# A change to a kernel

A Trainium2 kernel in raw Bass. Each change is traced through the code before it is run; then its result is given, and at the end why.

## The inputs

From the reference program:

~~~python
kernel_name = 'mk_xattn_ffn_d4_seqx_r4_33b433'
~~~

The reference program's inputs, by name, type and shape:

~~~text
x: float32 [2, 1024, 256]
ctx_1024: float32 [2, 77, 256]
mask_BxS2_bk0: bool [2, 77]
mask_BxS2_bf0: bool [2, 77]
mask_BxSxS2_bk0: bool [2, 1024, 77]
L0_xattn_ln_x_w: float32 [256]
L0_xattn_ln_x_b: float32 [256]
L0_xattn_ln_l_w: float32 [256]
L0_xattn_ln_l_b: float32 [256]
L0_xattn_Wq: float32 [256, 512]
L0_xattn_Wkv: float32 [256, 1024]
L0_xattn_q_scale: float32 [64]
L0_xattn_k_scale: float32 [64]
L0_xattn_Wo: float32 [512, 256]
L0_xattn_ln_o_w: float32 [256]
L0_xattn_ln_o_b: float32 [256]
L0_ffn_Wg: float32 [256, 8]
L0_ffn_W1: float32 [8, 256, 512]
L0_ffn_W2: float32 [8, 512, 256]
L1_xattn_Wq: float32 [256, 256]
L1_xattn_bq: float32 [256]
L1_xattn_Wk: float32 [256, 256]
L1_xattn_bk: float32 [256]
L1_xattn_Wv: float32 [256, 256]
L1_xattn_bv: float32 [256]
L1_xattn_Wo: float32 [256, 256]
L1_xattn_bo: float32 [256]
L1_ffn_ln1_g: float32 [256]
L1_ffn_ln1_b: float32 [256]
L1_ffn_w_qkv: float32 [256, 768]
L1_ffn_b_qkv: float32 [768]
L1_ffn_w_o: float32 [256, 256]
L1_ffn_b_o: float32 [256]
L1_ffn_ln2_g: float32 [256]
L1_ffn_ln2_b: float32 [256]
L1_ffn_gate_w: float32 [256, 8]
L1_ffn_gate_b: float32 [8]
L1_ffn_W1: float32 [8, 256, 1024]
L1_ffn_b1: float32 [8, 1024]
L1_ffn_W2: float32 [8, 1024, 256]
L1_ffn_b2: float32 [8, 256]
L2_xattn_Wq: float32 [256, 256]
L2_xattn_Wkv: float32 [512, 256]
L2_xattn_Wo: float32 [256, 256]
L2_xattn_nbias: float32 [1]
L2_ffn_gate_w: float32 [8, 256]
L2_ffn_gate_b: float32 [8]
L2_ffn_w1: float32 [8, 256, 1024]
L2_ffn_b1: float32 [8, 1024]
L2_ffn_w2: float32 [8, 1024, 256]
L2_ffn_b2: float32 [8, 256]
L3_xattn_Wq: float32 [256, 256]
L3_xattn_Wkv: float32 [512, 256]
L3_ffn_w_gate: float32 [704, 256]
L3_ffn_w_up: float32 [704, 256]
L3_ffn_w_down: float32 [256, 704]
~~~

## The kernel

This version passes the check below. Parts that the changes do not touch are left out, as marked.

~~~python
from contextlib import ExitStack
import numpy as np
import concourse.bass as bass
from concourse import mybir
ALU = mybir.AluOpType
ACT = mybir.ActivationFunctionType
AX = mybir.AxisListType
F32 = mybir.dt.float32
F32R = mybir.dt.float32r
BF16 = mybir.dt.bfloat16
I32 = mybir.dt.int32
U32 = mybir.dt.uint32
U8 = mybir.dt.uint8
P = 128
B, S, D = 2, 1024, 256
T = B * S
NT = T // P
BT = S // P
DC = D // P
KV = 77
# ... lines 21 to 38 left out
        done = self.stack.__exit__(*exc)
        Stage.retired = Stage.retired + self.semaphores
        return done
    def sb(self, name, shape, dt=F32):
        return self.stack.enter_context(self.nc.sbuf_tensor(f"{self.name}_{name}", shape, dt))
# ... lines 44 to 119 left out
def layer_norm(nc, core, name, rows_out=None, second_eps=None, gain=None, shift=None,
               source=None):
# ... lines 122 to 228 left out
def cross_attention(nc, core, name, wq, wk, wv, transposed, wo=None, bq=None, bk=None, bv=None, bo=None,
                    key_mask=None, pair_mask=None, nbias=None):
    soft = pair_mask is None
    SC = HD16 ** -0.5
    PARTS = B * DC
    QUAD = 4
    SIDE = P // QUAD
    QUADS = 2 * PARTS
    STEPS = 2 * QUADS
# ... lines 238 to 240 left out
    with Stage(nc, name) as st:
# ... lines 242 to 250 left out
        qT = st.sb("qT", [P, PARTS, S])
        probs = st.sb("probs", [KV, 2, QUAD, 512])
        sums = st.sb("sums", [P, 2, 2, 512])
# ... lines 254 to 257 left out
        if soft:
            q16 = st.sb("q16", [P, PARTS, S], BF16)
            k16 = st.sb("k16", [P, PARTS, 2, KV], BF16)
            one_row = st.sb("one_row", [P, 2])
            minus_max = st.sb("minus_max", [P, NT, BLOCK])
            q_half = st.sb("q_half", [P, 2, S])
        else:
            positive = st.sb("positive", [KV, 2, 2, 512])
            barred = st.sb("barred", [P, NT, KV])
            barredT = st.sb("barredT", [KV, B, S], BF16)
# ... lines 268 to 321 left out
        def _(pool):
# ... lines 323 to 331 left out
            for n in range(2 * PARTS):
                m, g = n // DC, n % DC
                part, x = DC * (m * 512 // S) + g, m * 512 % S
                pool.wait_ge(q_copied, n + 1)
                pool.tensor_copy(q16[:, part, x:x + 512], qT[:, part, x:x + 512]).then_inc(narrowed, 1)
        @block.tensor
        def _(pe):
# ... lines 339 to 359 left out
            def queries(m):
                for g in range(DC):
# ... lines 362 to 364 left out
                    elif n < 4:
# ... lines 366 to 372 left out
            def peak(job):
# ... lines 374 to 378 left out
                for g in range(DC):
                    for r in (2 * two, 2 * two + 1):
                        rows = slice(SIDE * r, SIDE * (r + 1))
                        done = pe.matmul(banks[:, 4 + r, 2 * g * KV:2 * (g + 1) * KV],
                                         q16[rows, DC * b + g, s * P:(s + 1) * P],
                                         k16[rows, DC * b + g, :, :], start=True, stop=(key_mask is None),
                                         tile_position=(SIDE * r, 0))
                        if key_mask is not None:
                            done = pe.matmul(banks[:, 4 + r, 2 * g * KV:2 * (g + 1) * KV], ones16[rows, :],
                                             mask_rows[rows, b, 0:2, :], start=False, stop=True,
                                             tile_position=(SIDE * r, 0))
# ... lines 390 to 420 left out
            def score(t):
# ... lines 422 to 425 left out
                for two in range(2):
                    if t:
                        pe.wait_ge(probs_done if soft else score_read, 2 * (t - 1) + two + 1)
                    for r in (2 * two, 2 * two + 1):
                        rows = slice(SIDE * r, SIDE * (r + 1))
                        now = q_half[rows, quad % 2, x:x + 512] if soft else qT[rows, part, x:x + 512]
                        done = pe.matmul(banks[0:KV, r, :], k_half[rows, odd, part, :], now, start=True, stop=soft,
                                         tile_position=(SIDE * r, 0))
# ... lines 434 to 441 left out
            def value(t):
# ... lines 443 to 446 left out
                for r, n in enumerate(heads_of(quad)):
                    done = pe.matmul(sums_ps[r * SIDE:(r + 1) * SIDE, t % 2, :], v_wide[:, n, :],
                                     probs[:, t % 2, r, :], start=True, stop=True, tile_position=(0, r * SIDE))
# ... lines 450 to 462 left out
            for t in range(STEPS):
# ... lines 464 to 466 left out
                if t % 2 == 0 and t + 2 < STEPS and soft:
# ... lines 468 to 470 left out
            value(STEPS - 1)
# ... lines 472 to 494 left out
        def _(act):
# ... lines 496 to 506 left out
            for n in range(2 * PARTS):
                m, g = n // DC, n % DC
                part, x = DC * (m * 512 // S) + g, m * 512 % S
# ... lines 510 to 521 left out
            for t in range(STEPS):
# ... lines 523 to 541 left out
            copy(STEPS - 1)
# ... lines 543 to 550 left out
        def _(dve):
# ... lines 552 to 557 left out
            after(dve.tensor_reduce(parity[:], core.head_mask[:].rearrange("p (r x) -> p x r", x=2), AX.X, ALU.add))
            if soft:
                after(dve.tensor_reduce(one_row[:], core.ident[:].rearrange("p (r x c) -> p c x r", x=2, c=HD16)[:, 0, :, :],
                                        AX.X, ALU.add))
# ... lines 562 to 575 left out
            for x in range(2):
                if soft:
                    after(dve.tensor_scalar(k16[:, :, x, :], kT[:], parity[:, x:x + 1], None, ALU.mult))
# ... lines 579 to 596 left out
            if soft:
                dve.wait_ge(cleared, 5 if key_mask is not None else 3)
                for job in range(JOBS):
# ... lines 600 to 602 left out
                    dve.tensor_reduce(goal[:, 2 * two:2 * two + 2, :],
                                      banks[:, 4 + 2 * two:6 + 2 * two, 0:QUAD * KV].rearrange(
                                          "p r (n k) -> p r n k", k=KV), AX.X, ALU.max,
# ... lines 606 to 637 left out
            for t in range(STEPS):
                if t % 2 == 0 and t + 2 < STEPS and soft:
# ... lines 640 to 666 left out
def gate(nc, core, name, routing, w, transposed, bias, kind, probs_out=None):
    SIDE = P // 4
    with Stage(nc, name) as st:
# ... lines 670 to 690 left out
        def chain(eng, sem, at=0):
            count = [at]
# ... lines 693 to 712 left out
        def _(pe):
# ... lines 714 to 720 left out
            for c in range(DC):
                for q in range(4):
                    done = pe.matmul(logitsT_ps[q * SIDE:(q + 1) * SIDE, :], w_sb[:, c, :],
                                     core.xT[:, c, q * 512:(q + 1) * 512], start=(c == 0), stop=(c == DC - 1),
                                     tile_position=(0, q * SIDE))
# ... lines 726 to 741 left out
        def _(dve):
# ... lines 743 to 755 left out
            if kind != "pair_softmax":
                after(dve.tensor_reduce(pick[:], score[:], AX.X, ALU.max))
# ... lines 758 to 760 left out
                after(dve.tensor_reduce(pick[:], work[:], AX.X, ALU.add))
# ... lines 762 to 766 left out
            for k in range(2):
                top_k = top[:, k, :].unsqueeze(2).to_broadcast(wide)
                after(dve.tensor_reduce(top[:, k, :], score[:], AX.X, ALU.max))
                after(dve.tensor_tensor(work[:], score[:], top_k, ALU.is_equal))
                after(dve.tensor_tensor(work[:], work[:], offset[:], ALU.mult))
                after(dve.tensor_reduce(pick[:], work[:], AX.X, ALU.min))
# ... lines 773 to 783 left out
def choose_for_experts(nc, core, name, probs, chosen):
    CAP = T // E
    BITS = 30
    with Stage(nc, name) as st:
# ... lines 788 to 833 left out
        def _(dve):
            STEPS = 4
# ... lines 836 to 841 left out
            with dve.Fori(0, BITS) as k:
                now = bit[:, bass.ds(k, 1)].to_broadcast([P, E])
                dve.tensor_tensor(candidate[:], least[:], now, ALU.bitwise_or).then_inc(step, 1)
                dve.wait_ge(step, STEPS * k + 1)
                dve.tensor_tensor(reached[:], probs[:], candidate[:].bitcast(F32).unsqueeze(1).to_broadcast([P, NT, E]),
                                  ALU.is_ge).then_inc(step, 1)
                dve.wait_ge(step, STEPS * k + 2)
                dve.tensor_reduce(of_partition[:], reached[:].rearrange("p t e -> p e t"), AX.X,
                                  ALU.add).then_inc(summed, 1)
                dve.wait_ge(counted, k + 1)
                dve.scalar_tensor_tensor(out=enough[:], in0=count_ps[:, 0:E], scalar=float(CAP), in1=now,
                                         op0=ALU.is_ge, op1=ALU.mult).then_inc(step, 1)
                dve.wait_ge(step, STEPS * k + 3)
                dve.tensor_tensor(least[:], least[:], enough[:], ALU.bitwise_or).then_inc(step, 1)
                dve.wait_ge(step, STEPS * k + 4)
            dve.sem_inc(least_ready, 1)
            dve.wait_ge(least_turned, 1)
            dve.tensor_copy(smallest_sb[:], least_ps[:, 0:1]).then_inc(step, 1)
            n = STEPS * BITS + 1
            dve.wait_ge(step, n)
            smallest = smallest_sb[:, 0:1]
            dve.tensor_scalar(rank[:], probsT[:], smallest, None, ALU.is_gt, ALU.add,
                              accum_out=count[:]).then_inc(step, 1)
            dve.tensor_scalar(hit[:], probsT[:], smallest, None, ALU.is_equal).then_inc(step, 1)
            dve.wait_ge(step, n + 2)
            dve.tensor_scalar(rest[:], count[:], -1.0, float(CAP), ALU.mult, ALU.add).then_inc(step, 1)
            dve.tensor_tensor_scan(rank[:], hit[:], zeros[:], 0.0, ALU.add, ALU.add).then_inc(step, 1)
            dve.wait_ge(step, n + 4)
            dve.scalar_tensor_tensor(out=hit[:], in0=rank[:], scalar=rest[:, 0:1], in1=hit[:], op0=ALU.is_le,
                                     op1=ALU.mult).then_inc(step, 1)
            dve.wait_ge(step, n + 5)
            dve.scalar_tensor_tensor(out=hit[:], in0=probsT[:], scalar=smallest, in1=hit[:], op0=ALU.is_gt,
                                     op1=ALU.add).then_inc(found, 1)
            dve.wait_ge(back_done, 1)
            dve.tensor_copy(chosen[:], back).then_inc(chosen_done, 1)
            dve.wait_ge(chosen_done, 1)
def pick_expert(nc, name, probs, chosen, routing):
    wide = [P, NT, E]
    with Stage(nc, name) as st:
        score = st.sb("score", wide)
        offset = st.sb("offset", wide)
        work = st.sb("work", wide)
        top = routing.top[:, 0, :]
        free = st.sb("free", [P, NT])
        offset_done, step = st.sem("offset_done"), st.sem("step")
        block = st.block()
        @block.gpsimd
        def _(pool):
            pool.iota(offset[:], pattern=[[0, NT], [1, E]], base=-E, channel_multiplier=0,
                      allow_small_or_imprecise_dtypes=True).then_inc(offset_done, 1)
        @block.vector
        def _(dve):
            n = 0
            def after(ins):
                nonlocal n
                ins.then_inc(step, 1)
                n += 1
                dve.wait_ge(step, n)
            def over_experts(x):
                return x[:].unsqueeze(2).to_broadcast(wide)
            after(dve.tensor_reduce(free[:], chosen[:], AX.X, ALU.max))
            after(dve.tensor_scalar(free[:], free[:], -1.0, 1.0, ALU.mult, ALU.add))
            after(dve.tensor_tensor(chosen[:], chosen[:], over_experts(free), ALU.add))
            after(dve.tensor_scalar(work[:], chosen[:], 2.0, -2.0, ALU.mult, ALU.add))
            after(dve.tensor_tensor(score[:], probs[:], work[:], ALU.add))
            after(dve.tensor_reduce(top, score[:], AX.X, ALU.max))
            after(dve.tensor_tensor(work[:], score[:], top.unsqueeze(2).to_broadcast(wide), ALU.is_equal))
            dve.wait_ge(offset_done, 1)
            after(dve.tensor_tensor(work[:], work[:], offset[:], ALU.mult))
            after(dve.tensor_reduce(free[:], work[:], AX.X, ALU.min))
            after(dve.tensor_tensor(routing.hot[:, 0, :, :], offset[:], over_experts(free), ALU.is_equal))
class HeadSpec:
    def __init__(self, heads, width, keys, scale, dtype, peak_rows, peak_row, split, q_units):
        self.heads, self.width, self.keys, self.scale, self.dtype = heads, width, keys, scale, dtype
        self.peak_rows, self.peak_row, self.split = peak_rows, peak_row, split
        self.n = B * heads
        self.chunks = -(-keys // P)
        self.q_units = q_units
        self.unit = S // q_units
        self.units = self.chunks * q_units
    def chunk_rows(self, c):
        return min(P, self.keys - c * P)
def pair_attention(nc, core, name, spec, qT, kT, q16, k16, mask_bias, values):
    HW, KEYS, CHUNKS, SC = spec.width, spec.keys, spec.chunks, spec.scale
    WC = spec.heads // 2
    PAIRS = B * WC
# ... lines 928 to 949 stand in the diff
    for t in range(STEPS + 4):
# ... lines 951 to 959 stand in the diff
    for t in range(-1, STEPS + 4):
        for item in work_at[t]:
            number[item] = count
            reader = "scalar" if item[0] == WEIGH else "vector"
            seen[reader] += 1
            reads.append((reader, seen[reader]))
            count += 1
# ... lines 967 to 973 stand in the diff
        probs = st.sb("probs", [P, SLOTS_OF_PROBS, 2, 512])
        by_vector, by_pool = (core.xT[:, x, :].rearrange("p (v r s) -> p v r s", v=2, r=2) for x in range(2))
        weights = st.sb("weights", [P, 512])
        compact = st.sb("compact", [P, 2, 2, 4])
        inverse = st.sb("inverse", [P, 2, 2, 4])
        spread = st.sb("spread", [P, 2, 512])
        weights_dram = nc.dram_tensor(f"{name}_inverse_rows", [2, 2, 512], F32, kind="Internal").ap()
        score_ps = st.ps("score_ps", [P, 2, 2, 512])
        sums_ps = st.ps("sums_ps", [P, 512])
        shared_ps = st.ps("shared_ps", [P, BANKS, 512])
        high_ones = st.sem("high_ones")
        prepared, ones_done = st.sem("prepared"), st.sem("ones_done")
        shared_done, shared_read, weights_copied = st.sem("shared_done"), st.sem("shared_read"), st.sem("weights_copied")
        minus_ready, high_done, max_ready = st.sem("minus_ready"), st.sem("high_done"), st.sem("max_ready")
        max_loaded = [st.sem(f"max_loaded{u}") for u in range(2)]
        score_done, exp_done, value_done = st.sem("score_done"), st.sem("exp_done"), st.sem("value_done")
        vector_added, pool_added = st.sem("vector_added"), st.sem("pool_added")
        sums_copied, compact_loaded = st.sem("sums_copied"), st.sem("compact_loaded")
        inverted, stored = st.sem("inverted"), st.sem("stored")
        spread_loaded = [st.sem(f"spread_loaded{u}") for u in range(2)]
        scaled = st.sem("scaled")
        block = st.block()
        def queries(t):
            g, half, _ = parts(t)
            b, c = place(g)
            return c, slice(b * S + half * 512, b * S + (half + 1) * 512)
        @block.sync
        def _(sp):
            def load_max(g):
                sp.wait_ge(max_ready, g + 1)
                for r in range(2):
                    for part in range(2):
                        row = HW * r + part
                        sp.dma_start(max_rows[row:row + 1, g % 2, :].bitcast(F32),
                                     max_parts[r * BT:(r + 1) * BT, part, :].bitcast(F32)).then_inc(max_loaded[g % 2], 16)
            def invert(w):
                v = w % 2
                sp.wait_ge(weights_copied, w + 1)
                for r in range(2):
                    sp.dma_start(compact[:, v, r, :], weights[HW * r:HW * r + 1, :]).then_inc(compact_loaded, 16)
                sp.wait_ge(inverted, w + 1)
                if w >= 2:
                    sp.wait_ge(spread_loaded[v], 32 * (w // 2))
                sp.dma_start(weights_dram[v, :, :].rearrange("r (p j) -> p r j", j=4), inverse[:, v, :, :]).then_inc(stored, 16)
                sp.wait_ge(stored, 16 * (w + 1))
                if w >= 2:
                    sp.wait_ge(scaled, w - 1)
                for r in range(2):
                    sp.dma_start(spread[HW * r:HW * (r + 1), v, :],
                                 weights_dram[v, r:r + 1, :].to_broadcast([HW, 512])).then_inc(spread_loaded[v], 16)
            sp.wait_ge(prepared, 2)
            for t in range(-1, STEPS + 4):
                for item in work_at[t]:
                    if item[0] == TURN:
                        load_max(item[1])
                    elif item[0] == WEIGH:
                        invert(item[1])
        @block.gpsimd
        def _(pool):
            pool.memset(ones[:], 1.0).then_inc(ones_done, 1)
            def add(t):
                g, half, c = parts(t)
                w = HALVES * g + half
                i = BY_POOL.index(c)
                pool.wait_ge(exp_done, t + 1)
                total = by_pool[:, w % 2, :, :]
                if i == 1:
                    if w >= 2:
                        pool.wait_ge(vector_added, VECTOR_ADDS * (w - 1))
                    first = probs[:, (t - c + BY_POOL[0]) % SLOTS_OF_PROBS, :, :]
                else:
                    pool.wait_ge(pool_added, POOL_ADDS * w + i - 1)
                    first = total
                pool.tensor_tensor(total, first, probs[:, t % SLOTS_OF_PROBS, :, :], ALU.add).then_inc(pool_added, 1)
            def scale(w):
                v = w % 2
                c, to = queries(w * CHUNKS)
                pool.wait_ge(spread_loaded[v], 32 * (w // 2 + 1))
                pool.wait_ge(sums_copied, w + 1)
                pool.tensor_tensor(qT[:, c, to], qT[:, c, to], spread[:, v, :], ALU.mult).then_inc(scaled, 1)
            for t in range(STEPS):
                g, half, c = parts(t)
                if c in BY_POOL[1:]:
                    add(t)
                if c == 7 and t >= CHUNKS:
                    scale(t // CHUNKS - 1)
            scale(HALVES * PAIRS - 1)
            pool.wait_ge(scaled, HALVES * PAIRS)
        @block.tensor
        def _(pe):
            def free(used):
                if used >= BANKS:
                    reader, n = reads[used - BANKS]
                    pe.wait_ge(weights_copied if reader == "scalar" else shared_read, n)
            def share(item):
                used = number[item]
                bank = shared_ps[:, used % BANKS, :]
                free(used)
                if item[0] == PEAK:
# ... lines 1073 to 1080 stand in the diff
                    pe.transpose(bank[0:2 * BT, 0:P], minus_max[:], core.ident[:]).then_inc(shared_done, 1)
                else:
                    w = item[1]
                    pe.wait_ge(vector_added, VECTOR_ADDS * (w + 1))
                    for r in range(2):
                        done = pe.matmul(bank[HW * r:HW * (r + 1), :], ones[:, 0:HW], by_vector[:, w % 2, r, :],
                                         start=True, stop=True, tile_position=(0, HW * r))
                    done.then_inc(shared_done, 1)
            def score(t):
                g, half, chunk = parts(t)
                b, c = place(g)
                rows = spec.chunk_rows(chunk)
                if t % PER == 0:
                    pe.wait_ge(max_loaded[g % 2], 64 * (g // 2 + 1))
                if t >= 2:
                    pe.wait_ge(exp_done, t - 1)
                for r in range(2):
                    of = slice(HW * r, HW * (r + 1))
                    pe.matmul(score_ps[0:rows, t % 2, r, :], ones2[of, 0:rows], max_rows[of, g % 2, half * 512:(half + 1) * 512],
                              start=True, stop=False, tile_position=(HW * r, 0))
                for r in range(2):
                    of = slice(HW * r, HW * (r + 1))
                    done = pe.matmul(score_ps[0:rows, t % 2, r, :], kT[of, c, b, chunk * P:chunk * P + rows],
                                     qT[of, c, queries(t)[1]], start=False, stop=True, tile_position=(HW * r, 0))
                done.then_inc(score_done, 1)
            def value(t):
                g, half, chunk = parts(t)
                b, c = place(g)
                rows = spec.chunk_rows(chunk)
                pe.wait_ge(exp_done, t + 1)
                if chunk == 0 and t:
                    pe.wait_ge(sums_copied, t // CHUNKS)
                for r in range(2):
                    done = pe.matmul(sums_ps[HW * r:HW * (r + 1), :], values[0:rows, b * spec.heads + 2 * c + r, chunk, :],
                                     probs[0:rows, t % SLOTS_OF_PROBS, r, :], start=(chunk == 0), stop=(chunk == CHUNKS - 1),
                                     tile_position=(0, HW * r))
                done.then_inc(value_done, 1)
            pe.wait_ge(ones_done, 1)
            pe.wait_ge(prepared, 2)
            for item in work_at[-1]:
                share(item)
            for t in range(STEPS):
                score(t)
                for item in work_at[t]:
                    share(item)
                if t:
                    value(t - 1)
            value(STEPS - 1)
            for t in range(STEPS, STEPS + 4):
                for item in work_at[t]:
                    share(item)
        @block.scalar
        def _(act):
            def copy(w):
                act.wait_ge(value_done, CHUNKS * (w + 1))
                c, to = queries(w * CHUNKS)
                act.activation(qT[:, c, to], sums_ps[:], ACT.Copy).then_inc(sums_copied, 1)
            def take(item):
                w, used = item[1], number[item]
                act.wait_ge(shared_done, used + 1)
                if w:
                    act.wait_ge(compact_loaded, 32 * w)
                act.activation(weights[:], shared_ps[:, used % BANKS, :], ACT.Copy).then_inc(weights_copied, 1)
            act.wait_ge(prepared, 2)
            for t in range(STEPS + 4):
                if t < STEPS:
                    g, half, chunk = parts(t)
                    rows = spec.chunk_rows(chunk)
                    act.wait_ge(score_done, t + 1)
                    if t >= SLOTS_OF_PROBS:
                        past = t - SLOTS_OF_PROBS
                        w, c = past // CHUNKS, past % CHUNKS
                        act.wait_ge(value_done, past + 1)
                        if c in BY_POOL:
                            act.wait_ge(pool_added, POOL_ADDS * w + max(BY_POOL.index(c), 1))
                        else:
                            act.wait_ge(vector_added, VECTOR_ADDS * w + max(BY_VECTOR.index(c), 1))
                    if chunk == CHUNKS - 1:
                        act.activation(probs[0:rows, t % SLOTS_OF_PROBS, :, :], score_ps[0:rows, t % 2, :, :], ACT.Exp,
                                       scale=SC, bias=mask_bias[0:rows, place(g)[0]:place(g)[0] + 1]).then_inc(exp_done, 1)
                    else:
                        act.activation(probs[:, t % SLOTS_OF_PROBS, :, :], score_ps[:, t % 2, :, :], ACT.Exp,
                                       scale=SC).then_inc(exp_done, 1)
                if t % CHUNKS == 0 and t:
                    copy(t // CHUNKS - 1)
                for item in work_at[t]:
                    if item[0] == WEIGH:
                        take(item)
        @block.vector
        def _(dve):
            def take(item):
                used = number[item]
                bank = shared_ps[:, used % BANKS, :]
                n = reads[used][1]
                if item[0] == PEAK:
                    _, g, s, x, r = item
# ... lines 1177 to 1184 stand in the diff
                        dve.tensor_reduce(minus_max[:], part_max[:, g % 2, :, :, :].rearrange("p r s x -> p (r s) x"),
                                          AX.X, ALU.max, negate=True).then_inc(minus_ready, 1)
                else:
                    g = item[1]
                    rows = bank[0:2 * BT, 0:P]
                    dve.wait_ge(shared_done, used + 1)
                    if g:
                        dve.wait_ge(max_loaded[(g - 1) % 2], 64 * ((g - 1) // 2 + 1))
                    if g >= 2:
                        dve.wait_ge(score_done, PER * (g - 1))
                    dve.tensor_copy(max_parts[:, 0, :], rows).then_inc(high_done, 1)
                    dve.wait_ge(high_done, g + 1)
                    dve.tensor_tensor(max_parts[:, 1, :], rows, max_parts[:, 0, :].bitcast(F32),
                                      ALU.subtract).then_inc(shared_read, 1)
                    dve.wait_ge(shared_read, n)
                    dve.sem_inc(max_ready, 1)
            def add(t):
                g, half, c = parts(t)
                w = HALVES * g + half
                i = BY_VECTOR.index(c)
                rows = spec.chunk_rows(c)
                dve.wait_ge(exp_done, t + 1)
                total = by_vector[0:rows, w % 2, :, :]
                if i == 1:
                    if w >= 2:
                        dve.wait_ge(shared_done, number[WEIGH, w - 2] + 1)
                    first = probs[0:rows, (t - c + BY_VECTOR[0]) % SLOTS_OF_PROBS, :, :]
                else:
                    dve.wait_ge(vector_added, VECTOR_ADDS * w + i - 1)
                    first = total
                dve.tensor_tensor(total, first, probs[0:rows, t % SLOTS_OF_PROBS, :, :], ALU.add).then_inc(vector_added, 1)
            def merge(w):
                dve.wait_ge(pool_added, POOL_ADDS * (w + 1))
                dve.wait_ge(vector_added, VECTOR_ADDS * w + VECTOR_ADDS - 1)
                total = by_vector[:, w % 2, :, :]
                dve.tensor_tensor(total, total, by_pool[:, w % 2, :, :], ALU.add).then_inc(vector_added, 1)
            def invert(w):
                dve.wait_ge(compact_loaded, 32 * (w + 1))
                if w >= 2:
                    dve.wait_ge(stored, 16 * (w - 1))
                dve.reciprocal(inverse[:, w % 2, :, :], compact[:, w % 2, :, :]).then_inc(inverted, 1)
            dve.memset(max_rows[:].bitcast(F32), 0.0).then_inc(prepared, 1)
            dve.memset(ones2[:].bitcast(F32), 0.0).then_inc(high_ones, 1)
            dve.wait_ge(high_ones, 1)
            for r in range(2):
                dve.memset(ones2[HW * r:HW * r + 2, :].bitcast(F32), 1.0).then_inc(high_ones, 1)
            dve.wait_ge(high_ones, 3)
            dve.sem_inc(prepared, 1)
            for item in work_at[-1]:
                take(item)
            for t in range(STEPS + 4):
                for item in work_at[t]:
                    if item[0] != WEIGH:
                        take(item)
                if 1 <= t <= STEPS and (t - 1) % CHUNKS in BY_VECTOR[1:]:
                    add(t - 1)
                w = t // CHUNKS - 1
                if t % CHUNKS == 2 and 0 <= w:
                    merge(w)
                if t % CHUNKS == 6 and 0 <= w and t < STEPS:
                    invert(w)
            invert(HALVES * PAIRS - 1)
QUAD = 4
def quad_attention(nc, core, name, q_dram, k_dram, values, q_narrow, k_narrow, out):
    W1 = HD16 + 1
    SIDE = P // QUAD
    SC = HD16 ** -0.5
    HALVES = S // 512
    PER = HALVES * BT
    GROUPS = B * H16 // QUAD
    STEPS = GROUPS * PER
    RING, SLOTS_OF_PROBS = 3, 3
    HL = 4 * HD16
    PEAKS = BT * HALVES * 2
    AHEAD = PEAKS + 8
    PEAK, TURN, FOLD = "peak", "turn", "fold"
    def place(g):
        b, c, x = g // 4, g // 2 % 2, g % 2
        return b, c, x
    def heads_of(g):
        b, c, x = place(g)
        return [b * H16 + GH * c + 2 * r + x for r in range(QUAD)]
    work_at = {t: [] for t in range(-1, STEPS + 1)}
    for m in range(GROUPS * PEAKS):
        g, s, x, pair = m // PEAKS, m % PEAKS // 4, m % 4 // 2, m % 2
        work_at[-1 if m < AHEAD else (m - AHEAD) // 2].append((PEAK, g, s, x, pair))
    for g in range(GROUPS):
        work_at[PER * (g - 1) + PER - (AHEAD - PEAKS) // 2 if g else -1].append((TURN, g))
        work_at[min(PER * (g + 1) + 2, STEPS)].append((FOLD, g))
    number, count = {}, 0
    for t in range(-1, STEPS + 1):
        for item in work_at[t]:
            number[item] = count
            count += 1
    with Stage(nc, name) as st:
        q = st.sb("q", [HL + 2, 2, QUAD, S], F32R)
        k = st.sb("k", [HL + 2, 2, QUAD, S], F32R)
        part_max = st.sb("part_max", [P, 2, QUAD, BT, HALVES])
# ... lines 1283 to 1285 left out
        sums = st.sb("sums", [P, HALVES, 512])
# ... lines 1287 to 1293 left out
        shared_done, shared_read = st.sem("shared_done"), st.sem("shared_read")
# ... lines 1295 to 1300 left out
        def _(sp):
            def load(g):
                u = g % 2
                n = heads_of(g)
                if g >= 2:
                    sp.wait_ge(score_done, QUAD * PER * (g - 1))
# ... lines 1307 to 1325 left out
        def _(pe):
            def share(item):
                used = number[item]
                two = shared_ps[:, used % 2, :, :]
                if used >= 2:
                    pe.wait_ge(shared_read, used - 1)
                if item[0] == PEAK:
                    _, g, s, x, pair = item
                    b, c, odd = place(g)
                    for i in range(2):
                        r = 2 * pair + i
                        rows = slice(32 * r, 32 * (r + 1))
                        at = b * S + s * P
                        done = pe.matmul(two[:, i, :], q_narrow[rows, c, at:at + P],
                                         k_narrow[rows, odd, c, b * S + x * 512:b * S + (x + 1) * 512],
                                         start=True, stop=True, tile_position=(32 * r, 0))
                elif item[0] == TURN:
# ... lines 1343 to 1349 left out
                done.then_inc(shared_done, 1)
            def score(t, r):
                g, half, c = t // PER, t % PER // BT, t % BT
                u = g % 2
                if t % PER == 0 and r == 0:
# ... lines 1355 to 1361 left out
            def value(t):
                g, c = t // PER, t % BT
# ... lines 1364 to 1366 left out
                for r, n in enumerate(heads_of(g)):
                    done = pe.matmul(sums_ps[r * SIDE:(r + 1) * SIDE, :], values[:, n, c, :],
                                     probs[:, t % SLOTS_OF_PROBS, r, :], start=(c == 0), stop=(c == BT - 1),
                                     tile_position=(0, r * SIDE))
                done.then_inc(value_done, 1)
            pe.wait_ge(ones_done, 1)
            for item in work_at[-1]:
                share(item)
            for t in range(STEPS):
                items = work_at[t]
# ... lines 1377 to 1384 left out
            value(STEPS - 1)
            for item in work_at[STEPS]:
                share(item)
        @block.scalar
        def _(act):
            def copy(part):
                act.wait_ge(value_done, BT * (part + 1))
                if part >= HALVES:
                    act.wait_ge(shared_done, number[FOLD, part // HALVES - 1] + 1)
                act.activation(sums[:, part % HALVES, :], sums_ps[:], ACT.Copy).then_inc(sums_copied, 1)
            for t in range(STEPS):
# ... lines 1396 to 1404 left out
            copy(STEPS // BT - 1)
        @block.vector
        def _(dve):
            def take(item):
                used = number[item]
                two = shared_ps[:, used % 2, :, :]
                dve.wait_ge(shared_done, used + 1)
                if item[0] == PEAK:
# ... lines 1413 to 1415 left out
                    dve.tensor_reduce(part_max[:, g % 2, 2 * pair:2 * pair + 2, s, x], two, AX.X,
                                      ALU.max).then_inc(shared_read, 1)
                    if (s, x, pair) == (BT - 1, HALVES - 1, 1):
                        dve.wait_ge(shared_read, used + 1)
                        dve.tensor_reduce(minus_max[:], part_max[:, g % 2, :, :, :].rearrange("p r s x -> p (r s) x"), AX.X,
                                          ALU.max, negate=True).then_inc(minus_ready, 1)
                elif item[0] == TURN:
# ... lines 1423 to 1428 left out
                    dve.tensor_tensor(max_rows[:, 1, :], rows, max_rows[:, 0, :].bitcast(F32),
                                      ALU.subtract).then_inc(shared_read, 1)
                    dve.wait_ge(shared_read, used + 1)
                    dve.sem_inc(max_ready, 1)
                else:
# ... lines 1434 to 1436 left out
                    if g:
                        dve.wait_ge(shared_read, number[FOLD, g - 1] + 1)
# ... lines 1439 to 1442 left out
                    dve.tensor_tensor(rows[:, :, :, odd, :], turned[:, :, :, 0:HD16],
                                      rsum[:].unsqueeze(3).to_broadcast([P, BT, QUAD, HD16]),
                                      ALU.mult).then_inc(shared_read, 1)
            dve.memset(k[HL:HL + 2, :, :, :].bitcast(F32), 1.0).then_inc(ones_done, 1)
            for t in range(-1, STEPS + 1):
                for item in work_at[t]:
                    take(item)
            dve.wait_ge(shared_read, count)
def output_normed(nc, core, name, outT, wo, gain, shift, chunks):
    GROUP = 4
    GROUPS = NT // GROUP
    with Stage(nc, name) as st:
# ... lines 1455 to 1457 left out
        rows = st.sb("rows", [P, NT, D])
# ... lines 1459 to 1489 left out
        def _(act):
            act.wait_ge(eps_done, 1)
            def roots(g):
                of = slice(g * GROUP, (g + 1) * GROUP)
# ... lines 1494 to 1502 left out
        def _(dve):
# ... lines 1504 to 1512 left out
            def apply(g):
                of = slice(g * GROUP, (g + 1) * GROUP)
# ... lines 1515 to 1533 left out
def output_rows(nc, core, name, spec, heads_out, wo, bo, target, norm=None, whole_rows=None):
# ... lines 1535 to 1546 left out
        rows = st.sb("rows", [P, NT if norm is not None else 1, D])
# ... lines 1548 to 1641 left out
def project_split(nc, core, name, w_qkv, b_qkv, q_dram, k_dram, values, q_narrow, k_narrow):
    QB = T // 512
    with Stage(nc, name) as st:
# ... lines 1645 to 1720 left out
        def _(dve):
            dve.tensor_reduce(parity[:], core.head_mask[:].rearrange("p (r x) -> p x r", x=2), AX.X,
# ... lines 1723 to 1742 left out
def project_normed(nc, core, name, spec, ctx, ln_w, ln_b, wq, wkv, q_scale, k_scale, mask, qT, kT, q16, k16,
                   mask_bias, values):
    HN, HW = spec.heads, spec.width
    W = HN * HW
    WC = W // P
    KEYS = spec.keys
    with Stage(nc, name) as st:
# ... lines 1750 to 1780 left out
        jobs += [(1, b, S, KV) for b in range(B)]
        v_jobs = [(t // BT, t % BT * P, P) for t in range(NT)] + [(b, S, KV) for b in range(B)]
        NJ = len(jobs)
        def source(b, x, rows):
            return [ctxT[:, c, b, :] if x == S else core.xT[:, c, b * S + x:b * S + x + rows] for c in range(DC)]
        @block.sync
        def _(sp):
# ... lines 1788 to 1792 left out
            for r in range(P // HW):
                sp.dma_start(scale_col[r * HW:(r + 1) * HW, 0:1], q_scale.rearrange("(p o) -> p o", o=1)).then_inc(loaded, 16)
                sp.dma_start(scale_col[r * HW:(r + 1) * HW, 1:2], k_scale.rearrange("(p o) -> p o", o=1)).then_inc(loaded, 16)
# ... lines 1796 to 1799 left out
        def _(pool):
            for i, (kind, b, x, rows) in enumerate(jobs[0:2 * NT]):
                pool.wait_ge(copied, i + 1)
                if kind:
                    pool.tensor_copy(k16[:, :, b, x:x + rows], kT[:, :, b, x:x + rows]).then_inc(narrowed, 1)
                else:
                    pool.tensor_copy(q16[:, :, b * S + x:b * S + x + rows], qT[:, :, b * S + x:b * S + x + rows]).then_inc(narrowed, 1)
            pool.wait_ge(narrowed, 2 * NT)
        n_loaded = 16 * (6 + B + 2 * (P // HW))
        @block.tensor
        def _(pe):
# ... lines 1811 to 1826 left out
            for i, (kind, b, x, rows) in enumerate(jobs):
                if x == S:
# ... lines 1829 to 1848 left out
        def _(act):
# ... lines 1850 to 1859 left out
            def copy(i):
                kind, b, x, rows = jobs[i]
                act.wait_ge(turned, i + 1)
                dst = kT[:, :, b, x:x + rows] if kind else qT[:, :, b * S + x:b * S + x + rows]
# ... lines 1864 to 1878 left out
        def _(dve):
# ... lines 1880 to 1904 left out
            def scale(i):
# ... lines 1906 to 1914 left out
                dve.tensor_tensor(unit[0:rows, i % 2, :].rearrange("p (h w) -> p h w", w=HW),
                                  row_ps[0:rows, i % 4, 0:W].rearrange("p (h w) -> p h w", w=HW),
                                  length[0:rows, i % 4, :].unsqueeze(2).to_broadcast([rows, HN, HW]),
                                  ALU.mult).then_inc(unit_done, 1)
            for i, (kind, b, x, rows) in enumerate(jobs):
                dve.wait_ge(squared, i + 1)
                dve.tensor_reduce(length[0:rows, i % 4, :], square[0:rows, i % 2, :].rearrange(
                    "p (h w) -> p h w", w=HW), AX.X, ALU.add).then_inc(summed, 1)
# ... lines 1923 to 1925 left out
            for i, (b, x, rows) in enumerate(v_jobs):
                dve.wait_ge(v_done, i + 1)
                dve.tensor_copy(values[0:rows, b * HN:(b + 1) * HN, x // P, 0:HW],
                                v_ps[0:rows, i % 2, 0:W].rearrange("p (h w) -> p h w", w=HW)).then_inc(v_copied, 1)
# ... lines 1930 to 1932 left out
            for b in range(B):
                if b:
                    dve.wait_ge(substituted, 3 * b)
                dve.tensor_tensor(filled[:], kT[:, :, b, S:KEYS], valid[:, b, :].unsqueeze(1).to_broadcast([P, WC, KV]),
# ... lines 1937 to 1940 left out
                dve.tensor_tensor(k16[:, :, b, S:KEYS], filled[:], from_first[:], ALU.add).then_inc(substituted, 1)
# ... lines 1942 to 1951 left out
def fp4_scale(dve, after, src, s, rows):
    after(dve.tensor_reduce(s.peak[0:rows, :], fp4_blocks(src), AX.X, ALU.max, apply_absolute_value=True))
# ... lines 1954 to 1975 left out
def fp4_weights(nc, core, name, rows_in, w_gate, w_up, w_down, gateT, upT, downT, I):
# ... lines 1977 to 1979 left out
    with Stage(nc, name) as st:
# ... lines 1981 to 1990 left out
        def _(pool):
# ... lines 1992 to 1998 left out
            for t in range(0, NT, TILES):
                part = slice(t * D, (t + TILES) * D)
# ... lines 2001 to 2071 left out
def fp4_ffn(nc, core, name, gateT, upT, downT, I):
    IC = -(-I // P)
    HI = I // 2
    with Stage(nc, name) as st:
# ... lines 2076 to 2148 left out
        def _(pe):
# ... lines 2150 to 2163 left out
            def body(t, u, i):
                pe.wait_ge(x_placed[u], 16 * (i + 1))
                at_least(pe, h_done, t)
                for w, bank in ((gateT, gate_ps), (upT, up_ps)):
                    for a in range(2):
                        for c in range(DC):
                            done = pe.matmul(bank[:, a, 0:HI], xqT[:, u, c, :], w[:, c, a * HI:(a + 1) * HI],
# ... lines 2171 to 2198 left out
        self.sb = stage.sb("w2", [P, E, F // P, D])
# ... lines 2200 to 2207 left out
def sparse_experts(nc, core, name, routing, rows, F, w1, second, b1, b2, func, affine=None):
# ... lines 2209 to 2217 left out
    with Stage(nc, name) as st:
# ... lines 2219 to 2249 left out
        columns = st.sb("columns", [P, 2, DC])
        w1_sb = st.sb("w1", [P, WB, DC, F])
        row_sb = st.sb("row", [P, WB, D])
# ... lines 2253 to 2458 left out
        def _(dve):
# ... lines 2460 to 2490 left out
            for k in range(K):
                after(dve.tensor_tensor(work[:], place[:], routing.hot[:, k, :, :], ALU.mult))
                after(dve.tensor_reduce(position[:, k, :], work[:], AX.X, ALU.add))
# ... lines 2494 to 2500 left out
            for k in range(K):
                part = slice(k * NT, (k + 1) * NT)
# ... lines 2503 to 2512 left out
            after(dve.tensor_reduce(slot_expert[:], slot_number[:], AX.X, ALU.add))
# ... lines 2514 to 2552 left out
def build(nc, a, out, stages=STAGES):
    Stage.retired = []
    with Stage(nc, "core") as top, nc.allow_non_contiguous_dma(reason="vectors of one number a partition"):
        core = Core(nc, top)
        load_inputs(nc, core, a["x"], a["ctx_1024"])
        if "L0_xattn" in stages:
            layer_norm(nc, core, "ln0x", second_eps=LN_EPS, gain=a["L0_xattn_ln_l_w"], shift=a["L0_xattn_ln_l_b"])
            spec = HeadSpec(8, 64, S + KV, 8.0, F32, 65, 65, False, 2)
            with Stage(nc, "self0") as att:
                WC = spec.heads * spec.width // P
                values = att.sb("values", [P, spec.n, spec.chunks, spec.width])
                qT, kT = att.sb("qT", [P, WC, T]), att.sb("kT", [P, WC, B, spec.keys])
                q16, k16 = att.sb("q16", [P, WC, T], BF16), att.sb("k16", [P, WC, B, spec.keys], BF16)
                mask_bias = att.sb("mask_bias", [KV, B])
                project_normed(nc, core, "qkv0", spec, a["ctx_1024"], a["L0_xattn_ln_x_w"], a["L0_xattn_ln_x_b"],
                               a["L0_xattn_Wq"], a["L0_xattn_Wkv"], a["L0_xattn_q_scale"], a["L0_xattn_k_scale"],
                               a["mask_BxS2_bk0"], qT, kT, q16, k16, mask_bias, values)
                pair_attention(nc, core, "heads0", spec, qT, kT, q16, k16, mask_bias, values)
# ... lines 2571 to 2573 left out
                rows = moe.sb("rows", [P, NT, D])
# ... lines 2575 to 2590 left out
        if "L1_ffn" in stages:
            with Stage(nc, "l1f") as keep:
                rows = keep.sb("rows", [P, NT, D])
                layer_norm(nc, core, "ln1f", rows_out=rows, second_eps=LN_EPS, gain=a["L1_ffn_ln1_g"],
                           shift=a["L1_ffn_ln1_b"])
                spec = HeadSpec(H16, HD16, S, HD16 ** -0.5, F32R, 4 * HD16, 4 * HD16, True, 2)
                with Stage(nc, "self1") as att:
# ... lines 2598 to 2600 left out
                    q_dram = nc.dram_tensor("l1_queries", [2, spec.n, HD16, S], F32, kind="Internal").ap()
                    k_dram = nc.dram_tensor("l1_keys", [2, spec.n, HD16, S], F32, kind="Internal").ap()
# ... lines 2603 to 2626 left out
                rows = moe.sb("rows", [P, NT, D])
# ... lines 2628 to 2642 left out
                rows = ffn.sb("rows", [P, NT, D])
# ... lines 2644 to 2650 left out
def kernel(**inputs):
# ... lines 2652 to 2660 left out
    out = nc.dram_tensor("out", (B, S, D), F32, kind="ExternalOutput").ap()
# ... lines 2662 to 2664 left out
~~~

## The check

Each version is built for the chip and then run in the instruction-level simulator with its race detector on. The run must end, and the outputs must be finite and agree with the reference within bounds. A version can fail by a data race, a semaphore race, a deadlock, NaN or inf, wrong values, a read of memory that it has not written, or a refusal by the build. The simulator fills memory that was never written with NaN and refuses most reads of bytes that still belong to an earlier tile. The race detector takes semaphore waits and drains, with what follows from them, as order. Queue order serves between TensorE's matmuls and transposes, except in the row-tile case below; on another engine it does not order a compute instruction's write after an earlier compute instruction's read, whatever the distance. It also counts as data races, when nothing orders them, two engines on one PSUM bank and 32-partition quadrant, reads included; two matmuls from different row tiles of one tiling mode into one bank and quadrant; and two Pool instructions in which different Q7 cores both read or both write the same 16 partitions, the cores being counted from each operand's start partition. A wait on an engine's compute instruction covers its earlier compute instructions. Most reads of SBUF or PSUM bytes last written under another tensor's name are refused, padding included.

## Change 1, to the kernel above

~~~diff
--- before.py
+++ after.py
@@ -928,22 +928,26 @@
     HALVES = S // 512
     PER = HALVES * CHUNKS
     STEPS = PAIRS * PER
-    THIRDS = 3
-    PIECE = KEYS // THIRDS
-    UNITS = BT * THIRDS * 2
+    TOKENS = S // 512
+    CONTEXTS = 2
+    EACH = BT // CONTEXTS
+    UNITS = 2 * (BT * TOKENS + CONTEXTS)
     SLOTS_OF_PROBS, BANKS = 5, 3
     LAST = KEYS - (CHUNKS - 1) * P
     BY_POOL = [1, 3, 5, 6, 7]
     BY_VECTOR = [0, 2, 4, CHUNKS - 1]
     POOL_ADDS, VECTOR_ADDS = len(BY_POOL) - 1, len(BY_VECTOR)
-    NO_UNITS, TURN_AT, WEIGH_AT = (3, 12), 15, {3: 1, 12: 0}
-    LEAD = 9
+    TURN_AT, WEIGH_AT = 15, {3: 1, 12: 0}
+    LEAD = 3 * 2
     PEAK, TURN, WEIGH = "peak", "turn", "weigh"
     def place(g):
         return g // WC, g % WC
     def parts(t):
         return t // PER, t % PER // CHUNKS, t % CHUNKS
-    units = [(PEAK, g, s, x, r) for g in range(PAIRS) for s in range(BT) for x in range(THIRDS) for r in range(2)]
+    units = []
+    for g in range(PAIRS):
+        units += [(PEAK, g, s, x, r) for s in range(BT) for x in range(TOKENS) for r in range(2)]
+        units += [(PEAK, g, i, TOKENS, r) for i in range(CONTEXTS) for r in range(2)]
     work_at = {t: [] for t in range(-1, STEPS + 4)}
     work_at[-1] = units[0:UNITS] + [(TURN, 0)] + units[UNITS:UNITS + LEAD]
     left = units[UNITS + LEAD:]
@@ -951,9 +955,9 @@
         g, s = t // PER, t % PER
         if s in WEIGH_AT and 0 <= HALVES * g + WEIGH_AT[s] - (s == 3) * HALVES < HALVES * PAIRS:
             work_at[t].append((WEIGH, HALVES * g + WEIGH_AT[s] - (s == 3) * HALVES))
-        if s not in NO_UNITS and t < STEPS:
-            work_at[t] += left[0:3]
-            left = left[3:]
+        if t < STEPS:
+            work_at[t] += left[0:2]
+            left = left[2:]
         if s == TURN_AT and g + 1 < PAIRS:
             work_at[t].append((TURN, g + 1))
     number, reads, count, seen = {}, [], 0, {"vector": 0, "scalar": 0}
@@ -967,7 +971,7 @@
     with Stage(nc, name) as st:
         ones = st.sb("ones", [P, P])
         ones2 = st.sb("ones2", [P, P], F32R)
-        part_max = st.sb("part_max", [P, 2, 2, BT, THIRDS])
+        part_max = st.sb("part_max", [P, 2, 2, BT, TOKENS + 1])
         minus_max = st.sb("minus_max", [P, 2 * BT])
         max_parts = st.sb("max_parts", [2 * BT, 2, P], F32R)
         max_rows = st.sb("max_rows", [P, 2, S], F32R)
@@ -1073,8 +1077,15 @@
                     _, g, s, x, r = item
                     b, c = place(g)
                     rows = slice(HW * r, HW * (r + 1))
+                    if x == TOKENS:
+                        for i in range(EACH):
+                            at = b * S + (s * EACH + i) * P
+                            done = pe.matmul(bank[:, i * KV:(i + 1) * KV], q16[rows, c, at:at + P], k16[rows, c, b, S:KEYS],
+                                             start=True, stop=True, tile_position=(HW * r, 0))
+                        done.then_inc(shared_done, 1)
+                        return
                     at = b * S + s * P
-                    pe.matmul(bank[:, 0:PIECE], q16[rows, c, at:at + P], k16[rows, c, b, x * PIECE:(x + 1) * PIECE],
+                    pe.matmul(bank, q16[rows, c, at:at + P], k16[rows, c, b, x * 512:(x + 1) * 512],
                               start=True, stop=True, tile_position=(HW * r, 0)).then_inc(shared_done, 1)
                 elif item[0] == TURN:
                     pe.wait_ge(minus_ready, item[1] + 1)
@@ -1177,8 +1188,13 @@
                     dve.wait_ge(shared_done, used + 1)
                     if g >= 2 and (s, x, r) == (0, 0, 0):
                         dve.wait_ge(minus_ready, g - 1)
-                    dve.tensor_reduce(part_max[:, g % 2, r, s, x:x + 1], bank[:, 0:PIECE], AX.X, ALU.max).then_inc(shared_read, 1)
-                    if (s, x, r) == (BT - 1, THIRDS - 1, 1):
+                    if x == TOKENS:
+                        dve.tensor_reduce(part_max[:, g % 2, r, s * EACH:(s + 1) * EACH, x],
+                                          bank[:, 0:EACH * KV].rearrange("p (s k) -> p s k", k=KV), AX.X,
+                                          ALU.max).then_inc(shared_read, 1)
+                    else:
+                        dve.tensor_reduce(part_max[:, g % 2, r, s, x:x + 1], bank, AX.X, ALU.max).then_inc(shared_read, 1)
+                    if (s, x, r) == (CONTEXTS - 1, TOKENS, 1):
                         dve.wait_ge(shared_read, n)
                         if g:
                             dve.wait_ge(shared_done, number[TURN, g - 1] + 1)
~~~

### Trace

1. The hunks.
- Hunk 1: `THIRDS`, `PIECE` and `NO_UNITS` go; `TOKENS`, `CONTEXTS`, `EACH` come; `UNITS`, `LEAD` and the list `units` change, which moves `work_at`, `number` and `reads`.
- Hunk 2: two units a step on every step, instead of three on most steps.
- Hunk 3: last dim of `part_max` becomes `TOKENS + 1`.
- Hunk 4: PE PEAK matmuls into `shared_ps`: a full 512-column form and a four-matmul context form; `shared_done`.
- Hunk 5: DVE reduces into `part_max`, `shared_read`, and the trigger of the `minus_max` reduce.

2. Constants. `HeadSpec(8, 64, S + KV, ...)` gives HW 64, KEYS 1101, CHUNKS 9, WC 4, PAIRS 8, HALVES 2, PER 18, STEPS 144, BT 8. Old: UNITS 48, 16 steps × 3 = 48 a group, so the counts agree. New: TOKENS 2, EACH 4, UNITS 2 × (16 + 2) = 36, and the list holds 8×2×2 + 2×2 = 36 a group. Eighteen steps × 2 = 36. `part_max` keeps its last dim of 3, so no space changes.

3. Are all units of group g issued before `(TURN, g)`? `work_at[-1]` holds units 0..35, TURN 0, and units 36..41. Step t takes units 42+2t and 43+2t. The last unit of group 1 is index 71, at 43 + 2t = 71, t = 14; TURN 1 stands at t = 15. For group h the last index is 36h + 35, t = 18h − 4, which is s = 14 of group h−1. For h = 7: index 287, t = 122, TURN 7 at t = 123. After that `left` is empty, and all 288 units are placed. At s = 15 the first two units of group g+2 come before `(TURN, g+1)`, as three did in the old list; their effect is taken in step 7.

4. Coverage of the maximum. x = 0, 1 read `k16[rows, c, b, 0:512]` and `512:1024`; the context form reads `S:KEYS` = 1024:1101, 77 columns. Together 0..1100. For context item s = 0, `at` covers query tiles 0..3; for s = 1, tiles 4..7. DVE writes `part_max[:, g % 2, r, s*4:(s+1)*4, 2]`, shape [P, 4] with step 3, from `bank[:, 0:308]` viewed as [P, 4, 77]; block i holds query tile s×4+i, matching the slot. All 2×8×3 entries of a parity are written each group before the final reduce, so nothing unwritten is read. The writers of `k16` are `pool.tensor_copy(k16[:, :, b, x:x + rows], ...)` and `dve.tensor_tensor(k16[:, :, b, S:KEYS], ...)`, the same range the old pieces read. The maximum is over the same values, hence the same numbers.

5. Legality of the matmuls. `bank` is `shared_ps[:, used % BANKS, :]`, 512 fp32, one bank; moving operand [64, 512] bf16, within the limit; `tile_position=(HW * r, 0)` matches rows starting at 0 or 64. The context outputs are columns 0:77, 77:154, 154:231, 231:308, fp32 so aligned, inside one bank. Does `start=True` on each damage earlier blocks? The Trainium skill, "PSUM — Partial Sum Buffer", states that such a matmul clears the written-bits of the bank, not the data, and warns of harm only to a later accumulating matmul. Each here has start and stop, nothing accumulates, and DVE reads only the 308 written columns. All four share one r, so they are of one row tile, where queue order serves. One increment on the last covers the three earlier ones. The `return` skips only the generic matmul; `free(used)` ran before it.

6. Bank rotation. Each item still gives one `shared_done` and one read increment. `free(used)` waits for the reader of item used−3, the last user of that bank, and that reader waited `shared_done >= used − 2`, so writes from different row tiles into one bank are ordered through DVE or ACT. `reads` is computed from `work_at` generically. First trips: item 3 waits `shared_read >= 1`; item 36 (TURN 0) waits 34; item 37 waits 35. Consecutive items with r = 0 and r = 1 land in different banks.

7. The trigger `(s, x, r) == (CONTEXTS - 1, TOKENS, 1)` = (1, 2, 1). Normal items have x ≤ 1, so it fires once, on the last unit of the group. It waits `shared_read >= n`, covering every earlier DVE reduce, then `shared_done >= number[TURN, g-1] + 1`, so the previous transpose has read `minus_max`. The other test, `(0, 0, 0)`, still matches only the first unit, since context items have x = 2. That unit of group g+2 at s = 15 overwrites parity g%2 after `minus_ready >= g + 1`, raised by the reduce that read that parity a group earlier. Later writes to the parity: each waits on `shared_done` but sits behind that wait on the same queue, which orders them too.

8. Deadlock and WEIGH neighbours. Steps s = 3 and s = 12 now hold WEIGH followed by two PEAK items. At t = 12: PE issues WEIGH 0 after `vector_added >= 4`, which `merge(0)` raises at DVE t = 11. DVE at t = 11 first takes units whose PE issue precedes, then `add` if due, then merge, needing `pool_added >= 4` from exps up to t = 7. DVE at t = 12 takes the two new PEAK items; PE issues them after WEIGH 0, freeing banks of the t = 11 units, already read. The first unit of t = 13 is three items after WEIGH 0 and waits `weights_copied >= 1`. ACT raises that at its t = 12 after exp(12), which needs `score_done >= 13` and `value_done >= 8`, both earlier in PE order, and `pool_added >= 4`, from exps up to t = 7. At t = 21, WEIGH 1: ACT needs `compact_loaded >= 32`, from SP `invert(0)` after `weights_copied >= 1`. SP order is load_max(0), invert(0), load_max(1), invert(1). `invert(0)` needs `inverted >= 1`, DVE t = 15, placed after `take(TURN 1)`. That take waits `shared_done` and `max_loaded[0] >= 64`, neither depending on SP progress past invert(0); TURN 1 on PE needs `minus_ready >= 2`, DVE t = 14, and the read of item used−3, the last unit of t = 14. The cycle does not close. In the tail, WEIGH 14 at t = 138 and WEIGH 15 at t = 147 have no units between them; TURN 7's neighbours precede, and `free` names readers already issued.

9. Ordering once carried by bank frees. `weights` reuse is guarded by `compact_loaded >= 32 * w`; `by_vector` reuse by `shared_done >= number[WEIGH, w-2] + 1`, with WEIGH w−2 issued six steps and more before that add; `max_parts` by `max_loaded`; `max_rows` by `score_done >= PER * (g - 1)` and `max_ready`. These explicit waits use `number` or step counts that follow the new list. Lines 967 to 970 are not printed.

10. Weighing. No fault was met: counts match, every `part_max` entry is written, banks are freed by explicit waits. The riskiest new access is the four `start=True` matmuls into one bank read as [P, 4, 77], closed by the shared row tile, `done.then_inc(shared_done, 1)` on the last and `dve.wait_ge(shared_done, used + 1)`. The version should pass.

Verdict before the run: it passes the check (chance of passing: 90 in 100).

### Result

The version passed the check. It also gave the right result on a Trainium2 chip.

## Why change 1 passed

A near version failed with a data race:

~~~text
PsumBankConflict: PSUM bank conflict (core 0): PE WRITE(heads0_shared_ps) and the earlier PE WRITE(heads0_shared_ps) both use PSUM bank 7, partitions 0-31, and nothing orders them: the earlier instruction is PE instruction #313 and engine PE is only synchronized with PE instructions through #310. PSUM collision: two Tensor Engine matmuls from different row tiles (stationary operands at SBUF partitions 0 and 64, tiling mode 64x128) write the same PSUM bank quadrant (partitions 0-127 and 0-127) without ordering. The PE array runs different row tiles of one tiling mode concurrently; on trn2 this is NRT error 1004 (PSUM_COLLISION) at 4 or more fp32 columns per matmul and silently wrong sums at 1 [cut]
~~~

From that version to this one (the hunks that bear on the fault; 3 others are left out):

~~~diff
--- before.py
+++ after.py
@@ -948,5 +948,5 @@
     for g in range(PAIRS):
         units += [(PEAK, g, s, x, r) for s in range(BT) for x in range(TOKENS) for r in range(2)]
-        units += [(PEAK, g, i, TOKENS, BOTH) for i in range(len(CONTEXTS))]
+        units += [(PEAK, g, i, TOKENS, r) for i in range(CONTEXTS) for r in range(2)]
     work_at = {t: [] for t in range(-1, STEPS + 4)}
     work_at[-1] = units[0:UNITS] + [(TURN, 0)] + units[UNITS:UNITS + LEAD]
@@ -1080,14 +1077,12 @@
                     _, g, s, x, r = item
                     b, c = place(g)
-                    if r == BOTH:
-                        for i in range(*CONTEXTS[s]):
-                            for r in range(2):
-                                rows = slice(HW * r, HW * (r + 1))
-                                at, to = b * S + i * P, (2 * (i - CONTEXTS[s][0]) + r) * KV
-                                done = pe.matmul(bank[:, to:to + KV], q16[rows, c, at:at + P], k16[rows, c, b, S:KEYS],
-                                                 start=True, stop=True, tile_position=(HW * r, 0))
+                    rows = slice(HW * r, HW * (r + 1))
+                    if x == TOKENS:
+                        for i in range(EACH):
+                            at = b * S + (s * EACH + i) * P
+                            done = pe.matmul(bank[:, i * KV:(i + 1) * KV], q16[rows, c, at:at + P], k16[rows, c, b, S:KEYS],
+                                             start=True, stop=True, tile_position=(HW * r, 0))
                         done.then_inc(shared_done, 1)
                         return
-                    rows = slice(HW * r, HW * (r + 1))
                     at = b * S + s * P
                     pe.matmul(bank, q16[rows, c, at:at + P], k16[rows, c, b, x * 512:(x + 1) * 512],
~~~

The easiest place to break was the context form, where several matmuls write one bank of `shared_ps` back to back with no wait between them. The deciding rule is in the message and in the Trainium skill, "PSUM — Partial Sum Buffer": writes from different row tiles of one tiling mode into one bank and quadrant collide unless ordered; matmuls of one row tile keep program order.

The near version looped `for r in range(2):` inside one item, so `tile_position=(HW * r, 0)` alternated between rows 0 and 64 into the same `bank`, at offsets `(2 * (i - CONTEXTS[s][0]) + r) * KV`. The message reports this: stationary operands at SBUF partitions 0 and 64, tiling mode 64x128, bank 7, the earlier write being PE instruction #313 with PE synchronized only through #310. The pair is likely an r = 0 and an r = 1 matmul of one context item. Disjoint columns did not help.

Here `for i in range(CONTEXTS) for r in range(2)` makes r part of the item, and `rows = slice(HW * r, HW * (r + 1))` is fixed before `for i in range(EACH)`. The next item takes another bank, and `free(used)` orders a bank's reuse through the reader of item used − 3, which waited on `shared_done`.

The trace in hindsight. Step 5 decided it: the four context matmuls share one r, hence one row tile. Step 6 closed reuse of a bank across row tiles through `free(used)`. The near version's conflict confirms that this was the live risk. One statement is false: step 9 says that lines 967 to 970 are not printed, but they stand in the third hunk of the diff, from `with Stage(nc, name) as st:` to `part_max`. The counts recompute: 36 units a group, last unit of group h at t = 18h − 4, 308 context columns, WEIGH 14 at t = 138 and WEIGH 15 at t = 147. Nothing in the trace rested on that statement; the pass settles the deadlock question of step 8.

To carry over. When several matmuls are packed into one PSUM bank with no wait between them, check that the row of `tile_position` is the same for all of them; different row tiles need separate banks or a semaphore chain, even on disjoint columns.
